# A change to a kernel

A Trainium2 kernel in raw Bass. Each change is traced through the code before it is run; then its result is given, and at the end why.

## The inputs

The reference program's inputs, by name, type and shape:

~~~text
x: float32 [12500, 32]
src: int32 [200000]
dst: int32 [200000]
edge_attr_16: float32 [200000, 16]
edge_attr_32: float32 [200000, 32]
L0_gnn_w: float32 [4, 32, 32]
L0_gnn_fc_w: float32 [1, 64]
L0_gnn_fc_b: float32 [1]
L0_gnn_bias: float32 [32]
L1_gnn_W1: float32 [32, 16]
L1_gnn_b1: float32 [16]
L1_gnn_W2: float32 [16, 32]
L1_gnn_b2: float32 [32]
L1_gnn_W3: float32 [32, 16]
L1_gnn_b3: float32 [16]
L1_gnn_W4: float32 [16, 32]
L1_gnn_b4: float32 [32]
L2_gnn_W1: float32 [80, 56]
L2_gnn_b1: float32 [56]
L2_gnn_W2: float32 [56, 32]
L2_gnn_b2: float32 [32]
L3_gnn_g: float32 [1, 32]
~~~

## The kernel

This version passes the check below. Parts that the changes do not touch are left out, as marked.

~~~python
import concourse.bass as bass
from concourse import mybir
from contextlib import ExitStack
f32 = mybir.dt.float32
bf16 = mybir.dt.bfloat16
i32 = mybir.dt.int32
ALU = mybir.AluOpType
ACT = mybir.ActivationFunctionType
AX = mybir.AxisListType
P = 128
N, E, F, HEADS, HID = 12500, 200000, 32, 4, 16
ATTR, MID = 16, 56
NJ = 100
NP_REAL = N // NJ
T = 1600
EP_REAL = E // T
N_PAD, E_PAD = P * NJ, P * T
TB = 32
NIT = T // (2 * TB)
CH = 8
STEPS = TB // CH
BIG = 3.4e38
MAGIC = 12582912.0
W_DS = 2 + ATTR + F
W_XA = HEADS + F
W_SS = 1 + W_XA + F
W_V = HEADS * F + HEADS + F
SPLITS = ((0, 112), (112, 125))
def hold(eng, sem, value, tick):
    eng.wait_ge(sem, value)
    eng.sem_inc(tick, 1)
class Build:
    def __init__(self, nc, a, out):
        self.nc, self.a, self.out, self.n, self.owned = nc, a, out, 0, {}
    def sb(self, ctx, name, shape, dt=f32):
        self.n += 1
        return ctx.enter_context(self.nc.sbuf_tensor(f"{name}_{self.n}", shape, dt))
    def ps(self, ctx, name, shape, dt=f32):
        self.n += 1
        return ctx.enter_context(self.nc.psum_tensor(f"{name}_{self.n}", shape, dt))
    def sem(self, ctx, name):
        self.n += 1
        s = self.nc.alloc_semaphore(f"{name}_{self.n}")
        if id(ctx) not in self.owned:
            self.owned[id(ctx)] = []
            ctx.callback(self.release, id(ctx))
        self.owned[id(ctx)].append(s)
        return s
    def release(self, key):
        self.nc.clear_and_free_semaphores(self.owned.pop(key))
        self.nc.all_engine_barrier()
    def dram(self, name, shape, dt=f32):
        return self.nc.dram_tensor(name, shape, dt, kind="Internal").ap()
    def setup(self, ctx):
        nc, a = self.nc, self.a
        sb = lambda name, shape, dt=f32: self.sb(ctx, name, shape, dt)
        self.irow = sb("irow", [P, P])
        self.ipart = sb("ipart", [P, 1])
        self.inode = sb("inode", [P, NJ])
        self.irow_b = sb("irow_b", [P, P], bf16)
        self.ident = sb("ident", [P, P])
        self.ident_b = sb("ident_b", [P, P], bf16)
        self.tri = sb("tri", [P, P])
# ... lines 64 to 71 stand in the diff
        self.s_v = self.dram("s_v", (E_PAD + 1, W_V))
        self.s_m = self.dram("s_m", (E_PAD + 1, HEADS))
        self.s_1 = self.dram("s_1", (E_PAD + 1, HID))
        self.s_1b = self.dram("s_1b", (E_PAD + 1, HID))
# ... lines 76 to 82 stand in the diff
                nc.gpsimd.iota(self.irow[:], [[1, P]], base=0, channel_multiplier=0,
                               allow_small_or_imprecise_dtypes=True)
                nc.gpsimd.iota(self.ipart[:], [[1, 1]], base=0, channel_multiplier=1,
                               allow_small_or_imprecise_dtypes=True)
                nc.gpsimd.iota(self.inode[:], [[1, NJ]], base=0, channel_multiplier=NJ,
                               allow_small_or_imprecise_dtypes=True)
                pool.drain().then_inc(s_io, 1)
            @block.vector
            def _(v):
# ... lines 92 to 96 left out
                v.drain().then_inc(s_ms, 1)
                v.wait_ge(s_io, 1)
# ... lines 99 to 103 left out
                v.wait_ge(s_in, 16 * 6)
                nc.vector.tensor_copy(self.edge[:, 0:T, :], ki[:])
            @block.sync
            def _(sp):
                sp.wait_ge(s_ms, 1)
                for lo, hi in SPLITS:
                    sp.dma_start(self.x[lo:hi], a["x"].rearrange("(p j) f -> p j f", j=NJ)[lo:hi]).then_inc(s_in, 16)
                    with nc.allow_non_contiguous_dma(reason="keys interleaved"):
                        for k, name in ((0, "dst"), (1, "src")):
                            sp.dma_start(ki[lo:hi, :, k], a[name].rearrange("(p t) -> p t", t=T)[lo:hi]).then_inc(s_in, 16)
                n = 0
# ... lines 115 to 174 stand in the diff
                    nc.vector.tensor_tensor(cnt[:], cnt[:], H[:, k, :], ALU.add)
                v.drain()
                nc.vector.tensor_tensor_scan(incl[:], self.ones[:, 0:NJ], cnt[:], 0.0, ALU.mult, ALU.add)
                v.drain().then_inc(s_rs, 1)
                v.wait_ge(s_pre, 1)
                nc.vector.tensor_tensor(start[:], incl[:], cnt[:], ALU.subtract)
# ... lines 181 to 188 left out
                nc.vector.tensor_scalar(t1[:], self.inode[:], float(E_PAD), None, ALU.add)
                nc.vector.scalar_tensor_tensor(t2[:], start[:], -1.0 - E_PAD, cnt[:], ALU.add, ALU.add)
                v.drain()
                nc.vector.tensor_tensor(start[:], start[:], t1[:], ALU.subtract)
                nc.vector.tensor_tensor(t2[:], t2[:], full[:], ALU.mult)
                v.drain()
                nc.vector.tensor_tensor(start[:], start[:], full[:], ALU.mult)
# ... lines 196 to 224 stand in the diff
            pT = self.ps(c, "pT", [P, CH, P], bf16)
# ... lines 226 to 233 stand in the diff
            s_pay = self.sem(c, "s_pay")
            extra = prepare(c)
            nload = loads(None, None, None, None, extra)
            block = c.enter_context(nc.Block())
            NS = 2 * STEPS
            target = rows
            @block.vector
            def _(v):
                def onehots(s, buf):
                    for k in range(CH):
                        t = s * CH + k
                        nc.vector.tensor_scalar(ohp[:, buf, k, :], self.irow_b[:], kb[:, 0, t:t + 1], None, ALU.is_equal)
# ... lines 246 to 288 stand in the diff
                    for k in range(CH):
                        mm = nc.tensor.transpose(pT[:, k, :], ohp[:, buf, k, :], self.ident_b[:])
# ... lines 291 to 319 stand in the diff
                    for s in range(NS):
                        h = s // STEPS
                        if s % STEPS == 0:
                            hold(pool, s_pay, i * 2 + h + 1, tick)
                        hold(pool, s_pos, i * NS + s + 1, tick)
# ... lines 325 to 328 left out
                for h in range(2):
                    pool.wait_ge(s_sc[h], NIT * TB * 16)
            @block.sync
            def _(sp):
                sp.wait_ge(s_prep, 1)
                for h in range(2):
                    loads(sp, 0, h, (pay, s_ld[h]), extra)
                with sp.Fori(0, NIT - 1) as i:
                    for h in range(2):
                        hold(sp, s_sc[h], (i + 1) * (TB * 16), tick)
# ... lines 339 to 349 stand in the diff
                    at = bass.ds((i * 2 + h) * TB, TB)
                    for lo, hi in SPLITS:
                        sp.dma_start(pay[lo:hi, h, :, 2:2 + ATTR], a16[lo:hi, at, :]).then_inc(done, 16)
                        sp.dma_start(pay[lo:hi, h, :, 2 + ATTR:W_DS], a32[lo:hi, at, :]).then_inc(done, 16)
# ... lines 354 to 360 stand in the diff
            "contm": self.sb(ctx, "contm", [P, T]),
            "fix": self.sb(ctx, "fix", [P, 1], i32),
            "w": self.sb(ctx, "w", [P, P]),
            "wm": self.sb(ctx, "wm", [P, P]),
        }
    def order(self, ctx, key, o=None):
        nc = self.nc
        o = o or self.order_tiles(ctx)
        with ExitStack() as c:
            prev = self.sb(c, "prev", [P, 1])
            last = self.sb(c, "lastk", [P, 1])
# ... lines 372 to 375 left out
            s_a, s_b, s_w, s_m = (self.sem(c, n_) for n_ in ("s_a", "s_b", "s_w", "s_m"))
            block = c.enter_context(nc.Block())
            @block.sync
            def _(sp):
                sp.wait_ge(s_a, 1)
                sp.dma_start(prev[1:P, :], last[0:P - 1, :]).then_inc(s_b, 16)
                sp.wait_ge(s_b, 16)
            @block.tensor
            def _(pe):
                pe.wait_ge(s_w, 1)
                nc.tensor.matmul(pw[:], wb[:], self.ident[:], start=True, stop=True).then_inc(s_m, 1)
            @block.vector
            def _(v):
                nc.vector.memset(prev[:], -1.0)
                nc.vector.tensor_copy(last[:], key[:, T - 1:T])
                v.drain().then_inc(s_a, 1)
# ... lines 392 to 394 left out
                v.wait_ge(s_b, 16)
# ... lines 396 to 413 left out
                v.wait_ge(s_m, 1)
# ... lines 415 to 420 left out
    def join(self, o, tail, W, s, is_max):
# ... lines 422 to 425 left out
        with ExitStack() as c:
# ... lines 427 to 432 left out
            s_t, s_s, s_b, s_g, s_r, s_o, s_d = (self.sem(c, n) for n in ("s_t", "s_s", "s_b", "s_g", "s_r", "s_o", "s_d"))
            block = c.enter_context(nc.Block())
            @block.tensor
            def _(pe):
                for k, (lo, hi) in enumerate(groups):
                    if k:
                        pe.wait_ge(s_d, k)
                    nc.tensor.transpose(pt[0:hi - lo, :], tail[:, lo:hi], self.ident[:]).then_inc(s_t, 1)
                    pe.wait_ge(s_s, k + 1)
                    nc.tensor.transpose(pb[:, 0:hi - lo], sT[0:hi - lo, 0:P], self.ident[0:hi - lo, 0:hi - lo]).then_inc(s_b, 1)
            @block.vector
            def _(v):
                nc.vector.memset(sT[:], neutral)
                v.drain()
                for k, (lo, hi) in enumerate(groups):
# ... lines 448 to 453 left out
                    v.wait_ge(s_b, k + 1)
# ... lines 455 to 460 left out
            def _(pool):
                nc.gpsimd.indirect_dma_start(row[:], None, s[:, :], bass.IndirectOffsetOnAxis(o["fix"][:, 0:1], 0)).then_inc(s_g, 16)
                pool.wait_ge(s_r, 1)
                nc.gpsimd.indirect_dma_start(s[:, :], bass.IndirectOffsetOnAxis(o["fix"][:, 0:1], 0), row[:], None).then_inc(s_o, 16)
                pool.wait_ge(s_o, 16)
    def fetch(self, s, idx, out):
        nc = self.nc
        with ExitStack() as c:
            s_g = self.sem(c, "s_g")
            block = c.enter_context(nc.Block())
            @block.gpsimd
            def _(pool):
                for j in range(NJ):
                    nc.gpsimd.indirect_dma_start(out[:, j, :], None, s[:, :], bass.IndirectOffsetOnAxis(idx[:, j:j + 1], 0)).then_inc(s_g, 16)
                pool.wait_ge(s_g, 16 * NJ)
    def spread(self, z, idx, rows, table=None):
        nc = self.nc
        with ExitStack() as c:
            s_g, s_t = self.sem(c, "s_g"), self.sem(c, "s_t")
# ... lines 480 to 485 stand in the diff
                    pool.wait_ge(s_g, 16 * NJ)
            @block.sync
            def _(sp):
                if table is not None:
                    sp.dma_start(table.rearrange("(p j) f -> p j f", j=NJ), rows[:]).then_inc(s_t, 16)
                    sp.wait_ge(s_t, 16)
    def first_rows(self, table, idx, out):
        nc = self.nc
        with ExitStack() as c:
            s_g = self.sem(c, "s_g")
            block = c.enter_context(nc.Block())
            @block.gpsimd
            def _(pool):
                nc.gpsimd.indirect_dma_start(out[:], None, table[:, :], bass.IndirectOffsetOnAxis(idx, 0)).then_inc(s_g, 16)
                pool.wait_ge(s_g, 16)
    def dense(self, src, J, K, M, weights, post):
        nc = self.nc
        G = NJ // J
        with ExitStack() as c:
# ... lines 505 to 507 left out
            s_t, s_c, s_m, s_p = (self.sem(c, n) for n in ("s_t", "s_c", "s_m", "s_p"))
            block = c.enter_context(nc.Block())
            @block.tensor
            def _(pe):
                for g in range(G + 1):
# ... lines 513 to 517 left out
                    if g >= 1:
# ... lines 519 to 521 left out
                        nc.tensor.matmul(po[(g - 1) % 2][:], xT[0:J * K, (g - 1) % 2, :], weights, start=True, stop=True).then_inc(s_m, 1)
            @block.scalar
            def _(act):
                for g in range(G):
                    act.wait_ge(s_t, g + 1)
                    if g >= 2:
                        act.wait_ge(s_m, g - 1)
                    nc.scalar.copy(xT[0:J * K, g % 2, :], pt[g % 2][0:J * K, :]).then_inc(s_c, 1)
            @block.vector
            def _(v):
                for g in range(G):
                    v.wait_ge(s_m, g + 1)
                    post(v, g, po[g % 2])
                    v.drain().then_inc(s_p, 1)
    def block_diagonal(self, ctx, w, K, M, J=4, transform=None):
        nc = self.nc
        wd = self.sb(ctx, "wd", [P, J * M])
        with ExitStack() as c:
            s_z, s_l = self.sem(c, "s_z"), self.sem(c, "s_l")
            block = c.enter_context(nc.Block())
            @block.vector
            def _(v):
                nc.vector.memset(wd[:], 0.0)
                v.drain().then_inc(s_z, 1)
            @block.sync
            def _(sp):
                sp.wait_ge(s_z, 1)
                for j in range(J):
                    sp.dma_start(wd[j * K:(j + 1) * K, j * M:(j + 1) * M], w).then_inc(s_l, 16)
                sp.wait_ge(s_l, 16 * J)
        return wd[0:J * K, :]
    def row_of(self, ctx, b, n, J=1):
        nc = self.nc
        t = self.sb(ctx, "bias", [P, J, n])
        with ExitStack() as c:
            s_l = self.sem(c, "s_l")
            block = c.enter_context(nc.Block())
            @block.sync
            def _(sp):
                for j in range(J):
                    sp.dma_start(t[:, j, :], b.rearrange("(o n) -> o n", o=1).to_broadcast([P, n])).then_inc(s_l, 16)
                sp.wait_ge(s_l, 16 * J)
        return t
    def norm(self, y):
        nc = self.nc
        with ExitStack() as c:
            m, q = self.sb(c, "m", [P, NJ]), self.sb(c, "q", [P, NJ])
            sq = self.sb(c, "sq", [P, NJ, F])
            s_v, s_q = self.sem(c, "s_v"), self.sem(c, "s_q")
# ... lines 571 to 591 left out
            def _(act):
                act.wait_ge(s_v, 1)
                nc.scalar.activation(q[:], q[:], ACT.Sqrt).then_inc(s_q, 1)
    def dst_order(self, ctx):
# ... lines 596 to 598 left out
        with ExitStack() as c:
            s_l = self.sem(c, "s_l")
            block = c.enter_context(nc.Block())
            @block.sync
            def _(sp):
                with nc.allow_non_contiguous_dma(reason="key columns of the sorted rows"):
                    sp.dma_start(self.edge[:, 0:T, :], self.ds.rearrange("(p t) w -> p t w", t=T)[:, :, 0:2]).then_inc(s_l, 16)
                sp.wait_ge(s_l, 16)
            @block.vector
            def _(v):
                v.wait_ge(s_l, 16)
                nc.vector.tensor_copy(self.src_i[:], self.edge[:, 0:T, 1])
                nc.vector.tensor_copy(self.key0_i[:], self.edge[:, 0:1, 0])
        return self.order(ctx, self.edge[:, 0:T, 0])
    def attention(self, d, first_d):
# ... lines 614 to 620 stand in the diff
                xa = self.sb(c, "xa", [P, NJ, W_XA])
                w_s = self.sb(c, "w_s", [F, HEADS, F])
                fc = self.sb(c, "fc", [F, 2 * F])
                fcb = self.sb(c, "fcb", [P, 1])
                pr = self.sb(c, "pr", [F, 2, HEADS, F])
                u = self.sb(c, "u", [F, 2 * HEADS])
                ud = self.sb(c, "ud", [P, 4 * 2 * HEADS])
                with ExitStack() as cc:
                    s_l, s_u, s_d = (self.sem(cc, n) for n in ("s_l", "s_u", "s_d"))
                    block = cc.enter_context(nc.Block())
                    @block.sync
                    def _(sp):
                        sp.dma_start(w_s[:], a["L0_gnn_w"].rearrange("h f o -> f h o")).then_inc(s_l, 16)
                        sp.dma_start(fc[:], a["L0_gnn_fc_w"].to_broadcast([F, 2 * F])).then_inc(s_l, 16)
                        sp.dma_start(fcb[:], a["L0_gnn_fc_b"].rearrange("(o n) -> o n", o=1).to_broadcast([P, 1])).then_inc(s_l, 16)
# ... lines 636 to 656 left out
            dsv = self.ds.rearrange("(p t) w -> p t w", t=T)
            def prepare(c):
# ... lines 659 to 663 left out
            def loads(sp, i, h, to, extra):
                if sp is not None:
# ... lines 666 to 668 left out
                    sp.dma_start(pay[:, h, :, 1 + W_XA:W_SS], dsv[:, at, 2 + ATTR:W_DS]).then_inc(done, 16)
                return 2
            def fill(v, i, h, pay, extra):
                zt, carry, cb = extra
                at = bass.ds((i * 2 + h) * TB, TB)
                nc.vector.tensor_copy(cb[:], d["cont"][:, at])
                nc.vector.tensor_copy(pay[:, h, :, 0], self.edge[:, at, 1])
                v.drain()
                for f in range(W_XA):
# ... lines 678 to 684 stand in the diff
            s = self.order_tiles(o_ctx)
            with ExitStack() as c:
                ka = self.sb(c, "ka", [P, T, 1 + HEADS])
                s_l = self.sem(c, "s_l")
                with ExitStack() as cc:
                    block = cc.enter_context(nc.Block())
                    @block.sync
                    def _(sp):
                        sp.dma_start(ka[:], ssv[:, :, 0:1 + HEADS]).then_inc(s_l, 16)
                        sp.wait_ge(s_l, 16)
                    @block.vector
                    def _(v):
                        v.wait_ge(s_l, 16)
                        nc.vector.tensor_copy(key0[:], ka[:, 0:1, 0])
                self.order(None, ka[:, :, 0], s)
                with ExitStack() as cc:
                    s_v, s_o = self.sem(cc, "s_v"), self.sem(cc, "s_o")
                    block = cc.enter_context(nc.Block())
                    @block.vector
                    def _(v):
                        for k in range(HEADS):
                            nc.vector.tensor_tensor_scan(ka[:, :, 1 + k], s["contm"][:], ka[:, :, 1 + k], -BIG, ALU.min, ALU.max)
                        v.drain().then_inc(s_v, 1)
                    @block.sync
                    def _(sp):
                        sp.wait_ge(s_v, 1)
                        sp.dma_start(self.s_m[0:E_PAD].rearrange("(p t) w -> p t w", t=T), ka[:, :, 1:1 + HEADS]).then_inc(s_o, 16)
                        sp.wait_ge(s_o, 16)
# ... lines 713 to 720 left out
                    def _(v):
                        nc.vector.tensor_tensor(mx[:], mx[:], ab[:, :, 0:HEADS], ALU.add)
                        v.drain()
                        nc.vector.scalar_tensor_tensor(ab[:, :, HEADS:], mx[:], 0.2, mx[:], ALU.mult, ALU.max)
# ... lines 725 to 732 left out
    def attention_edges(self, s, tail, key0, e_d, ssv):
# ... lines 734 to 736 left out
        with ExitStack() as c:
# ... lines 738 to 740 left out
            V = self.sb(c, "V", [P, 2, TB, W_V])
# ... lines 742 to 745 left out
            s_ld = [self.sem(c, "s_ld") for _ in range(2)]
            s_st = [self.sem(c, "s_st") for _ in range(2)]
            s_e, s_p, s_r, s_v, tick = (self.sem(c, n) for n in ("s_e", "s_p", "s_r", "s_v", "tick"))
# ... lines 749 to 779 left out
            def _(act):
                with act.Fori(0, NIT) as i:
                    for h in range(2):
                        hold(act, s_e, i * 2 + h + 1, tick)
                        nc.scalar.activation(p[:, h], e[:, h], ACT.Exp).then_inc(s_p, 1)
# ... lines 785 to 817 left out
                def _(sp):
                    sp.dma_start(w[:], a["L0_gnn_w"].rearrange("h f o -> (h f) o")).then_inc(s_l, 16)
# ... lines 820 to 841 left out
    def gather_sum(self, d, y_d, s_dram, tail):
        nc = self.nc
        sv = s_dram[0:E_PAD].rearrange("(p t) w -> p t w", t=T)
        with ExitStack() as c:
            buf = self.sb(c, "buf", [P, 2, TB, HID])
# ... lines 847 to 854 left out
            def _(act):
                with act.Fori(0, NIT) as i:
                    for h in range(2):
                        hold(act, s_free[h], i + 1, tick)
                        nc.scalar.copy(idx[:, h, :], self.src_i[:, bass.ds((i * 2 + h) * TB, TB)]).then_inc(s_i, 1)
            @block.gpsimd
            def _(pool):
                with pool.Fori(0, NIT) as i:
                    for h in range(2):
                        hold(pool, s_i, i * 2 + h + 1, tick)
                        for t in range(TB):
                            nc.gpsimd.indirect_dma_start(buf[:, h, t, :], None, y_d[:, :],
                                                         bass.IndirectOffsetOnAxis(idx[:, h, t:t + 1], 0)).then_inc(s_g[h], 16)
# ... lines 868 to 915 left out
                    def _(v):
                        nc.vector.tensor_tensor(h[:], h[:], y[:], ALU.add)
                        v.drain()
                        nc.vector.tensor_tensor(h[:], h[:], b_in[:].to_broadcast([P, NJ, HID]), ALU.add)
                        v.drain()
                        nc.vector.tensor_scalar(h[:], h[:], 0.0, None, ALU.max)
# ... lines 922 to 935 left out
    def edge_mlp(self, d, first_d, last_d):
        nc, a = self.nc, self.a
        D = 2 * F + ATTR
        with ExitStack() as top:
# ... lines 940 to 943 left out
            dsv = self.ds.rearrange("(p t) w -> p t w", t=T)
            sv = self.s_2[0:E_PAD].rearrange("(p t) w -> p t w", t=T)
            with ExitStack() as c:
# ... lines 947 to 951 left out
                V = self.sb(c, "V", [P, 2, TB, F])
# ... lines 953 to 957 left out
                pT = [self.ps(c, "pT", [D, 4 * P]) for _ in range(2)]
# ... lines 959 to 961 left out
                with ExitStack() as cc:
                    s_m, s_l = self.sem(cc, "s_m"), self.sem(cc, "s_l")
                    block = cc.enter_context(nc.Block())
                    @block.vector
                    def _(v):
                        nc.vector.memset(w1[:], 0.0)
                        nc.vector.memset(b1[:], 1.0)
                        nc.vector.memset(tail[:], -BIG)
                        v.drain().then_inc(s_m, 1)
# ... lines 971 to 983 left out
                s_i, s_f, s_T, s_c, s_1, s_h, s_2, s_y, s_v, s_free, s_z, tick = (self.sem(c, n) for n in names)
# ... lines 985 to 1010 left out
                def _(pool):
                    with pool.Fori(0, NIT) as i:
                        for h in range(2):
                            hold(pool, s_i, i * 2 + h + 1, tick)
                            for t in range(TB):
                                nc.gpsimd.indirect_dma_start(et[:, h, t, 0:F], None, x_d[:, :],
                                                             bass.IndirectOffsetOnAxis(idx[:, h, t:t + 1], 0)).then_inc(s_g[h], 16)
                @block.vector
                def _(v):
# ... lines 1020 to 1028 left out
                    with v.Fori(0, NIT) as i:
# ... lines 1030 to 1036 left out
                        for h in range(2):
                            for q in range(NQ):
                                hold(v, s_z, (i * 2 + h) * NQ + q + 1, tick)
                                nc.vector.scalar_tensor_tensor(hT[:, q % 2, :], zT[:, q % 2, :], 0.01, zT[:, q % 2, :],
                                                               ALU.mult, ALU.max).then_inc(s_h, 1)
# ... lines 1042 to 1050 left out
                def _(pe):
                    with pe.Fori(0, NIT) as i:
                        for h in range(2):
                            hold(pe, s_g[h], (i + 1) * (16 * TB), tick)
                            hold(pe, s_f, i * 2 + h + 1, tick)
                            for q in range(NQ + 2):
                                n = (i * 2 + h) * NQ
                                if q < NQ:
                                    for k in range(4):
                                        mm = nc.tensor.transpose(pT[q % 2][:, k * P:(k + 1) * P], et[:, h, 4 * q + k, :], self.ident[:])
                                    mm.then_inc(s_T, 1)
# ... lines 1062 to 1064 left out
                                if q >= 2:
# ... lines 1066 to 1068 left out
                                    for k in range(4):
                                        mm = nc.tensor.matmul(p2[:, 4 * (q - 2) + k, :], hT[:, (q - 2) % 2, k * P:(k + 1) * P], w2[:],
                                                              start=True, stop=True)
                            mm.then_inc(s_2, 1)
                            hold(pe, s_y, i * 2 + h + 1, tick)
                @block.scalar
                def _(act):
                    with act.Fori(0, NIT) as i:
                        for h in range(2):
                            n = (i * 2 + h) * NQ
                            for q in range(NQ + 1):
                                if q < NQ:
                                    hold(act, s_T, n + q + 1, tick)
                                    nc.scalar.copy(eT[:, q % 2, :], pT[q % 2][:]).then_inc(s_c, 1)
                                if q >= 1:
                                    hold(act, s_1, n + q, tick)
                                    nc.scalar.activation(zT[:, (q - 1) % 2, :], p1[(q - 1) % 2][:], ACT.Identity,
                                                         bias=b1[0:MID + 1, 0:1]).then_inc(s_z, 1)
                            hold(act, s_2, i * 2 + h + 1, tick)
                            for k in range(2):
                                o = slice(k * TB // 2, (k + 1) * TB // 2)
                                last = nc.scalar.copy(V[:, h, o, :], p2[:, o, :])
                            last.then_inc(s_y, 1)
# ... lines 1092 to 1098 left out
                    def _(v):
                        nc.vector.tensor_tensor(y[:], y[:], self.x[:], ALU.max)
                        v.drain()
                        nc.vector.tensor_tensor(y[:], y[:], self.x[:], ALU.add)
                self.norm(y)
    def finish(self):
        nc = self.nc
        with ExitStack() as c:
# ... lines 1107 to 1110 left out
                def _(v):
                    nc.vector.tensor_tensor(y[:], self.x[:], self.edge_sum[:], ALU.add)
            self.norm(y)
            s_o = self.sem(c, "s_o")
            block = c.enter_context(nc.Block())
            @block.sync
            def _(sp):
                for lo, hi in SPLITS:
                    sp.dma_start(self.out.rearrange("(p j) f -> p j f", j=NJ)[lo:hi], self.x[lo:hi]).then_inc(s_o, 16)
# ... lines 1120 to 1125 stand in the diff
            self.sort_by_dst(first_d, last_d)
            d = self.dst_order(top)
            self.attention(d, first_d)
            self.gin(d, last_d)
            self.edge_mlp(d, first_d, last_d)
            self.finish()
_INS = ["x", "src", "dst", "edge_attr_16", "edge_attr_32", "L0_gnn_w", "L0_gnn_fc_w", "L0_gnn_fc_b", "L0_gnn_bias",
# ... lines 1133 to 1148 left out
~~~

## The check

Each version is built for the chip and then run in the instruction-level simulator with its race detector on. The run must end, and the outputs must be finite and agree with the reference within bounds. A version can fail by a data race, a semaphore race, a deadlock, NaN or inf, wrong values, a read of memory that it has not written, or a refusal by the build. The simulator fills memory that was never written with NaN and refuses most reads of bytes that still belong to an earlier tile.

## Change 1, to the kernel above

~~~diff
--- before.py
+++ after.py
@@ -64,8 +64,8 @@
         self.tri_b = sb("tri_b", [P, P], bf16)
         self.ones = sb("ones", [P, P])
         self.x = sb("x", [P, NJ, F])
-        self.zero = sb("zero", [P, 1600])
-        self.edge = sb("edge", [P, T + CH, 2])
+        self.zero = sb("zero", [P, T // 2])
+        self.edge = sb("edge", [P, T + 2 * CH, 2])
         self.z_x = self.dram("z_x", (E_PAD + N_PAD, W_XA))
         self.z_e = self.dram("z_e", (E_PAD + N_PAD, 2 * HEADS))
         self.z_2 = self.dram("z_2", (E_PAD + N_PAD, F))
@@ -76,7 +76,8 @@
         self.s_2 = self.dram("s_2", (E_PAD + 1, F))
         with ExitStack() as c:
             ki = self.sb(c, "ki", [P, T, 2], i32)
-            s_in, s_z, s_io, s_ms = (self.sem(c, n) for n in ("s_in", "s_z", "s_io", "s_ms"))
+            s_in, s_io, s_ms = (self.sem(c, n) for n in ("s_in", "s_io", "s_ms"))
+            self.s_z = self.sem(ctx, "s_z")
             block = c.enter_context(nc.Block())
             @block.gpsimd
             def _(pool):
@@ -115,60 +116,57 @@
                 for z in (self.z_x, self.z_e, self.z_2):
                     w = z.shape[1]
                     rows = z[0:E_PAD].rearrange("(p t) w -> p (t w)", p=P)
-                    for k in range(w):
-                        sp.dma_start(rows[:, k * T:(k + 1) * T], self.zero[:]).then_inc(s_z, 16)
+                    for k in range(2 * w):
+                        sp.dma_start(rows[:, k * T // 2:(k + 1) * T // 2], self.zero[:]).then_inc(self.s_z, 16)
                         n += 1
                 for s in (self.s_v, self.s_m, self.s_1, self.s_1b, self.s_2):
-                    sp.dma_start(s[E_PAD:E_PAD + 1, :], self.zero[0:1, 0:s.shape[1]]).then_inc(s_z, 16)
+                    sp.dma_start(s[E_PAD:E_PAD + 1, :], self.zero[0:1, 0:s.shape[1]]).then_inc(self.s_z, 16)
                     n += 1
-                sp.wait_ge(s_z, 16 * n)
-                sp.wait_ge(s_in, 16 * 6)
-    def csr(self, ctx, which, first=None, last=None):
-        nc = self.nc
-        kp = self.sb(ctx, "kp", [P, T + CH])
-        kj = self.sb(ctx, "kj", [P, T + CH])
-        C = self.sb(ctx, "C", [P, CH, NJ])
-        first = first or self.sb(ctx, "first", [P, NJ], i32)
-        last = last or self.sb(ctx, "last", [P, NJ], i32)
+                self.zeroed = 16 * n
+    def csr(self, ctx, digits, which, C, first, last):
+        nc = self.nc
+        kp, kj = digits
         with ExitStack() as c:
             H = self.sb(c, "H", [P, CH, NJ])
             cnt, incl, start, full, t1, t2 = (self.sb(c, n, [P, NJ]) for n in ("cnt", "incl", "start", "full", "t1", "t2"))
-            kb = self.sb(c, "kb", [P, 2, 2 * TB])
+            kbp = self.sb(c, "kbp", [P, 2 * TB])
+            kbj = self.sb(c, "kbj", [P, 2 * TB])
             ohp = self.sb(c, "ohp", [P, 2, CH, P], bf16)
             ohj = self.sb(c, "ohj", [P, 2, CH, P], bf16)
             Hp = self.ps(c, "Hp", [P, 2, CH, P])
             pre = self.ps(c, "pre", [P, 1])
-            s_oh, s_h, s_rs, s_pre, tick = (self.sem(c, n) for n in ("s_oh", "s_h", "s_rs", "s_pre", "tick"))
+            names = ("s_dig", "s_kp", "s_oj", "s_op", "s_mm", "s_add", "s_rs", "s_pre", "tick")
+            s_dig, s_kp, s_oj, s_op, s_mm, s_add, s_rs, s_pre, tick = (self.sem(c, n) for n in names)
             block = c.enter_context(nc.Block())
             NS = 2 * STEPS
+            GS = NS // 2
             @block.vector
             def _(v):
                 key = self.edge[:, :, which]
                 nc.vector.memset(H[:], 0.0)
+                nc.vector.memset(Hp[:, 1], 0.0)
                 nc.vector.tensor_scalar(kp[:], key, 1.0 / NJ, -0.495, ALU.mult, ALU.add)
                 v.drain()
                 nc.vector.tensor_scalar(kp[:], kp[:], MAGIC, MAGIC, ALU.add, ALU.subtract)
-                v.drain()
+                v.drain().then_inc(s_dig, 1)
                 nc.vector.scalar_tensor_tensor(kj[:], kp[:], -float(NJ), key, ALU.mult, ALU.add)
                 v.drain()
-                v.sem_inc(s_h, 1)
                 with v.Fori(0, NIT) as i:
-                    nc.vector.tensor_copy(kb[:, 0, :], kp[:, bass.ds(i * 2 * TB, 2 * TB)])
-                    nc.vector.tensor_copy(kb[:, 1, :], kj[:, bass.ds(i * 2 * TB, 2 * TB)])
+                    nc.vector.tensor_copy(kbj[:], kj[:, bass.ds(i * 2 * TB, 2 * TB)])
                     v.drain()
                     for s in range(NS):
+                        hold(v, s_mm, i * NS + s + 1, tick)
                         for k in range(CH):
-                            t = s * CH + k
-                            nc.vector.tensor_scalar(ohp[:, s % 2, k, :], self.irow_b[:], kb[:, 0, t:t + 1], None, ALU.is_equal)
-                            nc.vector.tensor_scalar(ohj[:, s % 2, k, 0:NJ], self.irow_b[:, 0:NJ], kb[:, 1, t:t + 1], None, ALU.is_equal)
-                        v.drain().then_inc(s_oh, 1)
-                        hold(v, s_h, i * NS + s + 1, tick)
-                        if s > 0:
-                            nc.vector.tensor_tensor(H[:], H[:], Hp[:, (s - 1) % 2, :, 0:NJ], ALU.add)
-                            v.drain()
-                    hold(v, s_h, i * NS + NS + 1, tick)
-                    nc.vector.tensor_tensor(H[:], H[:], Hp[:, (NS - 1) % 2, :, 0:NJ], ALU.add)
+                            oh = nc.vector.tensor_scalar(ohj[:, s % 2, k, 0:NJ], self.irow_b[:, 0:NJ],
+                                                         kbj[:, s * CH + k:s * CH + k + 1], None, ALU.is_equal)
+                        oh.then_inc(s_oj, 1)
+                        if s % GS == 1:
+                            nc.vector.tensor_tensor(H[:], H[:], Hp[:, (s // GS + 1) % 2, :, 0:NJ], ALU.add)
+                            v.drain().then_inc(s_add, 1)
                     v.drain()
+                v.wait_ge(s_mm, NIT * NS + 2)
+                nc.vector.tensor_tensor(H[:], H[:], Hp[:, 1, :, 0:NJ], ALU.add)
+                v.drain()
                 nc.vector.tensor_tensor(cnt[:], H[:, 0, :], H[:, 1, :], ALU.add)
                 for k in range(2, CH):
                     v.drain()
@@ -196,29 +194,47 @@
                 nc.vector.tensor_scalar(last[:], t2[:], float(E_PAD), None, ALU.add)
                 v.drain()
                 nc.vector.tensor_tensor(first[:], start[:], t1[:], ALU.add)
+            @block.gpsimd
+            def _(pool):
+                pool.wait_ge(s_dig, 1)
+                with pool.Fori(0, NIT) as i:
+                    hold(pool, s_mm, i * NS + 1, tick)
+                    nc.gpsimd.tensor_copy(kbp[:], kp[:, bass.ds(i * 2 * TB, 2 * TB)]).then_inc(s_kp, 1)
+                    hold(pool, s_kp, i + 1, tick)
+                    for s in range(NS):
+                        hold(pool, s_mm, i * NS + s + 1, tick)
+                        for k in range(CH):
+                            oh = nc.gpsimd.tensor_scalar(ohp[:, s % 2, k, :], self.irow_b[:], kbp[:, s * CH + k:s * CH + k + 1], None, ALU.is_equal)
+                        oh.then_inc(s_op, 1)
             @block.tensor
             def _(pe):
+                pe.sem_inc(s_mm, 1)
+                pe.sem_inc(s_mm, 1)
+                pe.sem_inc(s_add, 1)
                 with pe.Fori(0, NIT) as i:
                     for s in range(NS):
-                        hold(pe, s_oh, i * NS + s + 1, tick)
+                        hold(pe, s_oj, i * NS + s + 1, tick)
+                        hold(pe, s_op, i * NS + s + 1, tick)
+                        if s % GS == 0:
+                            hold(pe, s_add, i * 2 + s // GS + 1, tick)
                         for k in range(CH):
-                            mm = nc.tensor.matmul(Hp[:, s % 2, k, 0:NJ], ohp[:, s % 2, k, :], ohj[:, s % 2, k, 0:NJ],
-                                                  start=True, stop=True)
-                        mm.then_inc(s_h, 1)
+                            mm = nc.tensor.matmul(Hp[:, s // GS, k, 0:NJ], ohp[:, s % 2, k, :], ohj[:, s % 2, k, 0:NJ],
+                                                  start=(s % GS == 0 and k % 4 == 0), stop=(s % GS == GS - 1),
+                                                  skip_group_check=True)
+                        mm.then_inc(s_mm, 1)
                 pe.wait_ge(s_rs, 1)
                 nc.tensor.matmul(pre[:], self.tri[:], incl[:, NJ - 1:NJ], start=True, stop=True).then_inc(s_pre, 1)
-        return kp, kj, C, first, last
     def sort(self, digits, C, W, rows, prepare, loads, fill):
         nc = self.nc
         kp, kj = digits
         with ExitStack() as c:
             pay = self.sb(c, "pay", [P, 2, TB, W])
             pos = self.sb(c, "pos", [P, 2, TB], i32)
-            kb = self.sb(c, "kb", [P, 2, 2 * TB + CH])
-            ohp = self.sb(c, "ohp", [P, 2, CH, P], bf16)
-            ohj = self.sb(c, "ohj", [P, 2, CH, P], bf16)
-            ohT = self.sb(c, "ohT", [P, CH, P])
-            ohTb = self.sb(c, "ohTb", [P, CH, P], bf16)
+            kb = self.sb(c, "kb", [P, 2, 2 * TB + 2 * CH])
+            ohp = self.sb(c, "ohp", [P, 4, CH, P], bf16)
+            ohj = self.sb(c, "ohj", [P, 4, CH, P], bf16)
+            ohT = self.sb(c, "ohT", [P, 2, CH, P])
+            ohTb = self.sb(c, "ohTb", [P, 2, CH, P], bf16)
             Lm = self.sb(c, "Lm", [P, CH, P], bf16)
             g = self.sb(c, "g", [P, CH, NJ])
             posf = self.sb(c, "posf", [P, CH])
@@ -226,8 +242,8 @@
             pS = self.ps(c, "pS", [P, CH, P])
             pD = self.ps(c, "pD", [P, CH, P])
             pG = self.ps(c, "pG", [P, CH, P])
-            names = ("s_oh", "s_T", "s_cp", "s_S", "s_L", "s_G", "s_C", "s_pos", "tick", "s_pre")
-            s_oh, s_T, s_cp, s_S, s_L, s_G, s_C, s_pos, tick, s_prep = (self.sem(c, n) for n in names)
+            names = ("s_oh", "s_T", "s_cp", "s_S", "s_L", "s_G", "s_C", "s_D", "s_pos", "tick", "s_pre")
+            s_oh, s_T, s_cp, s_S, s_L, s_G, s_C, s_D, s_pos, tick, s_prep = (self.sem(c, n) for n in names)
             s_ld = [self.sem(c, "s_ld") for _ in range(2)]
             s_sc = [self.sem(c, "s_sc") for _ in range(2)]
             s_free = [self.sem(c, "s_free") for _ in range(2)]
@@ -246,43 +262,47 @@
                         nc.vector.tensor_scalar(ohj[:, buf, k, 0:NJ], self.irow_b[:, 0:NJ], kb[:, 1, t:t + 1], None, ALU.is_equal)
                     v.drain().then_inc(s_oh, 1)
                 nc.vector.memset(pay[:], 0.0)
-                nc.vector.tensor_copy(kb[:, 0, 0:CH], kp[:, 0:CH])
-                nc.vector.tensor_copy(kb[:, 1, 0:CH], kj[:, 0:CH])
+                nc.vector.tensor_copy(kb[:, 0, 0:2 * CH], kp[:, 0:2 * CH])
+                nc.vector.tensor_copy(kb[:, 1, 0:2 * CH], kj[:, 0:2 * CH])
                 v.drain().then_inc(s_prep, 1)
                 onehots(0, 0)
+                onehots(1, 1)
+                v.drain()
                 with v.Fori(0, NIT) as i:
-                    nc.vector.tensor_copy(kb[:, 0, :], kp[:, bass.ds(i * 2 * TB, 2 * TB + CH)])
-                    nc.vector.tensor_copy(kb[:, 1, :], kj[:, bass.ds(i * 2 * TB, 2 * TB + CH)])
-                    v.drain()
+                    nc.vector.tensor_copy(kb[:, 0, :], kp[:, bass.ds(i * 2 * TB, 2 * TB + 2 * CH)])
+                    nc.vector.tensor_copy(kb[:, 1, :], kj[:, bass.ds(i * 2 * TB, 2 * TB + 2 * CH)])
                     for s in range(NS):
                         h = s // STEPS
                         if s % STEPS == 0:
                             hold(v, s_ld[h], (i + 1) * (16 * nload), tick)
+                            v.drain()
                             fill(v, i, h, pay, extra)
                             v.drain().then_inc(s_pay, 1)
                         hold(v, s_S, i * NS + s + 1, tick)
-                        nc.vector.tensor_tensor(Lm[:], pS[:], self.tri_b[:].unsqueeze(1).to_broadcast([P, CH, P]), ALU.mult)
-                        v.drain().then_inc(s_L, 1)
-                        onehots(s + 1, (s + 1) % 2)
+                        nc.vector.tensor_tensor(Lm[:], pS[:], self.tri_b[:].unsqueeze(1).to_broadcast([P, CH, P]), ALU.mult).then_inc(s_L, 1)
+                        onehots(s + 2, (s + 2) % 4)
                         hold(v, s_G, i * NS + s + 1, tick)
-                        nc.vector.tensor_tensor(g[:], pG[:, :, 0:NJ], ohj[:, s % 2, :, 0:NJ], ALU.mult)
-                        nc.vector.tensor_tensor(C[:], C[:], pD[:, :, 0:NJ], ALU.add)
-                        v.drain().then_inc(s_C, 1)
+                        hold(v, s_D, i * NS + s + 1, tick)
+                        nc.vector.tensor_tensor(C[:], C[:], pD[:, :, 0:NJ], ALU.add).then_inc(s_C, 1)
+                        nc.vector.tensor_tensor(g[:], pG[:, :, 0:NJ], ohj[:, s % 4, :, 0:NJ], ALU.mult)
+                        v.drain()
                         nc.vector.tensor_reduce(posf[:], g[:], AX.X, ALU.add)
                         v.drain()
                         o = (s % STEPS) * CH
                         nc.vector.tensor_copy(pos[:, h, o:o + CH], posf[:]).then_inc(s_pos, 1)
+                    v.drain()
             @block.scalar
             def _(act):
-                def copies():
-                    nc.scalar.copy(ohT[:], pT[:])
-                    nc.scalar.copy(ohTb[:], pT[:]).then_inc(s_cp, 1)
-                act.wait_ge(s_T, 1)
-                copies()
+                def copies(buf):
+                    nc.scalar.copy(ohTb[:, buf], pT[:])
+                    nc.scalar.copy(ohT[:, buf], pT[:]).then_inc(s_cp, 1)
+                for n in range(2):
+                    act.wait_ge(s_T, n + 1)
+                    copies(n)
                 with act.Fori(0, NIT) as i:
                     for s in range(NS):
-                        hold(act, s_T, i * NS + s + 2, tick)
-                        copies()
+                        hold(act, s_T, i * NS + s + 3, tick)
+                        copies(s % 2)
             @block.tensor
             def _(pe):
                 def turn(buf):
@@ -291,29 +311,32 @@
                     mm.then_inc(s_T, 1)
                 def pairs(buf):
                     for k in range(CH):
-                        nc.tensor.matmul(pS[:, k, :], ohTb[:, k, :], ohTb[:, k, :], start=True, stop=True)
+                        mm = nc.tensor.matmul(pS[:, k, :], ohTb[:, buf, k, :], ohTb[:, buf, k, :], start=True, stop=True)
+                    mm.then_inc(s_S, 1)
                 def counts(buf):
                     for k in range(CH):
                         mm = nc.tensor.matmul(pD[:, k, 0:NJ], ohp[:, buf, k, :], ohj[:, buf, k, 0:NJ], start=True, stop=True)
-                    mm.then_inc(s_S, 1)
+                    mm.then_inc(s_D, 1)
                 pe.wait_ge(s_oh, 1)
                 turn(0)
                 pe.wait_ge(s_cp, 1)
                 pairs(0)
                 counts(0)
+                pe.wait_ge(s_oh, 2)
+                turn(1)
                 with pe.Fori(0, NIT) as i:
                     for s in range(NS):
                         hold(pe, s_L, i * NS + s + 1, tick)
                         for k in range(CH):
-                            nc.tensor.matmul(pG[:, k, 0:NJ], ohT[:, k, :], C[:, k, :], start=True, stop=False)
-                            mm = nc.tensor.matmul(pG[:, k, 0:NJ], Lm[:, k, :], ohj[:, s % 2, k, 0:NJ], start=False, stop=True)
+                            nc.tensor.matmul(pG[:, k, 0:NJ], ohT[:, s % 2, k, :], C[:, k, :], start=True, stop=False)
+                            mm = nc.tensor.matmul(pG[:, k, 0:NJ], Lm[:, k, :], ohj[:, s % 4, k, 0:NJ], start=False, stop=True)
                         mm.then_inc(s_G, 1)
-                        hold(pe, s_oh, i * NS + s + 2, tick)
-                        turn((s + 1) % 2)
                         hold(pe, s_cp, i * NS + s + 2, tick)
                         pairs((s + 1) % 2)
                         hold(pe, s_C, i * NS + s + 1, tick)
-                        counts((s + 1) % 2)
+                        counts((s + 1) % 4)
+                        hold(pe, s_oh, i * NS + s + 3, tick)
+                        turn((s + 2) % 4)
             @block.gpsimd
             def _(pool):
                 with pool.Fori(0, NIT) as i:
@@ -339,11 +362,16 @@
                         loads(sp, i + 1, h, (pay, s_ld[h]), extra)
     def sort_by_dst(self, first_d, last_d):
         nc, a = self.nc, self.a
-        with ExitStack() as c:
-            kp, kj, C, _, _ = self.csr(c, 0, first_d, last_d)
-            self.ds = self.dram("ds", (E_PAD, W_DS))
-            a16 = a["edge_attr_16"].rearrange("(p t) f -> p t f", t=T)
-            a32 = a["edge_attr_32"].rearrange("(p t) f -> p t f", t=T)
+        self.ds = self.dram("ds", (E_PAD, W_DS))
+        a16 = a["edge_attr_16"].rearrange("(p t) f -> p t f", t=T)
+        a32 = a["edge_attr_32"].rearrange("(p t) f -> p t f", t=T)
+        dsv = self.ds.rearrange("(p t) w -> p t w", t=T)
+        with ExitStack() as c:
+            digits = [self.sb(c, n, [P, T + 2 * CH]) for n in ("kp", "kj")]
+            C = self.sb(c, "C", [P, CH, NJ])
+            falls = self.sb(c, "falls", [P, 1], i32)
+            self.lay_down(falls, dsv, a16, a32)
+            self.csr(c, digits, 0, C, first_d, last_d)
             def loads(sp, i, h, to, extra):
                 if sp is not None:
                     pay, done = to
@@ -354,7 +382,60 @@
                 return 4
             def fill(v, i, h, pay, extra):
                 nc.vector.tensor_copy(pay[:, h, :, 0:2], self.edge[:, bass.ds((i * 2 + h) * TB, TB), :])
-            self.sort((kp, kj), C, W_DS, self.ds, lambda c: None, loads, fill)
+            self.laid_down()
+            unsorted = nc.values_load(falls[0:1, 0:1], min_val=0, max_val=E_PAD)
+            with nc.If(unsorted > 0):
+                self.sort(digits, C, W_DS, self.ds, lambda c: None, loads, fill)
+    def lay_down(self, falls, dsv, a16, a32):
+        nc = self.nc
+        self.s_lay = self.sem(self.top, "s_lay")
+        with ExitStack() as c:
+            prev, last, n = (self.sb(c, k, [P, 1]) for k in ("prev", "lastk", "n"))
+            lt = self.sb(c, "lt", [P, T])
+            pn = self.ps(c, "pn", [P, 1])
+            s_a, s_b, s_n, s_m = (self.sem(c, k) for k in ("s_a", "s_b", "s_n", "s_m"))
+            block = c.enter_context(nc.Block())
+            @block.vector
+            def _(v):
+                key = self.edge[:, 0:T, 0]
+                nc.vector.memset(prev[:], -1.0)
+                nc.vector.tensor_copy(last[:], key[:, T - 1:T])
+                v.drain().then_inc(s_a, 1)
+                nc.vector.tensor_tensor(lt[:, 1:T], key[:, 1:T], key[:, 0:T - 1], ALU.is_lt)
+                v.wait_ge(s_b, 16)
+                nc.vector.tensor_tensor(lt[:, 0:1], key[:, 0:1], prev[:], ALU.is_lt)
+                v.drain()
+                nc.vector.reduce_sum(n[:], lt[:], AX.X)
+                v.drain().then_inc(s_n, 1)
+                v.wait_ge(s_m, 1)
+                nc.vector.tensor_copy(falls[:], pn[:])
+            @block.tensor
+            def _(pe):
+                pe.wait_ge(s_n, 1)
+                nc.tensor.matmul(pn[:], self.ones[:], n[:], start=True, stop=True).then_inc(s_m, 1)
+            @block.sync
+            def _(sp):
+                sp.wait_ge(s_a, 1)
+                sp.dma_start(prev[1:P, :], last[0:P - 1, :]).then_inc(s_b, 16)
+                sp.wait_ge(s_b, 16)
+            @block.scalar
+            def _(act):
+                pads = self.ds[E:E_PAD].rearrange("a w -> (a w)").rearrange("(p c) -> p c", p=P)
+                piece = pads.shape[1] // 3
+                for k in range(3):
+                    act.dma_start(pads[:, k * piece:(k + 1) * piece], self.zero[:, 0:piece]).then_inc(self.s_lay, 16)
+                act.wait_ge(self.s_lay, 48)
+                with nc.allow_non_contiguous_dma(reason="key columns"):
+                    act.dma_start(dsv[:, :, 0:2], self.edge[:, 0:T, :]).then_inc(self.s_lay, 16)
+                for lo, hi in SPLITS:
+                    act.dma_start(dsv[lo:hi, :, 2:2 + ATTR], a16[lo:hi]).then_inc(self.s_lay, 16)
+                    act.dma_start(dsv[lo:hi, :, 2 + ATTR:W_DS], a32[lo:hi]).then_inc(self.s_lay, 16)
+    def laid_down(self):
+        nc = self.nc
+        with nc.Block() as block:
+            @block.sync
+            def _(sp):
+                sp.wait_ge(self.s_lay, 16 * 8)
     def order_tiles(self, ctx):
         return {
             "cont": self.sb(ctx, "cont", [P, T]),
@@ -480,6 +561,8 @@
             block = c.enter_context(nc.Block())
             @block.gpsimd
             def _(pool):
+                if z is not None:
+                    pool.wait_ge(self.s_z, self.zeroed)
                 for j in range(NJ if z is not None else 0):
                     nc.gpsimd.indirect_dma_start(z[:, :], bass.IndirectOffsetOnAxis(idx[:, j:j + 1], 0), rows[:, j, :], None).then_inc(s_g, 16)
                 if z is not None:
@@ -614,7 +697,11 @@
         nc, a = self.nc, self.a
         with ExitStack() as top:
             ab = self.sb(top, "ab", [P, NJ, 2 * HEADS])
-            kp, kj, C, first_s, last_s = self.csr(top, 1)
+            first_s, last_s = (self.sb(top, n, [P, NJ], i32) for n in ("first_s", "last_s"))
+            sorting = top.enter_context(ExitStack())
+            digits = [self.sb(sorting, n, [P, T + 2 * CH]) for n in ("kp", "kj")]
+            C = self.sb(sorting, "C", [P, CH, NJ])
+            self.csr(sorting, digits, 1, C, first_s, last_s)
             self.ss = self.dram("ss", (E_PAD, W_SS))
             xa_d = self.dram("xa_d", (N_PAD, W_XA))
             with ExitStack() as c:
@@ -678,7 +765,8 @@
                     nc.vector.tensor_tensor_scan(pay[:, h, :, 1 + f], cb[:], zt[:, h, :, f], carry[:, f:f + 1], ALU.mult, ALU.add)
                 v.drain()
                 nc.vector.tensor_copy(carry[:], pay[:, h, TB - 1, 1:1 + W_XA])
-            self.sort((kp, kj), C, W_SS, self.ss, prepare, loads, fill)
+            self.sort(digits, C, W_SS, self.ss, prepare, loads, fill)
+            sorting.close()
             o_ctx = top.enter_context(ExitStack())
             ssv = self.ss.rearrange("(p t) w -> p t w", t=T)
             key0 = self.sb(o_ctx, "key0", [P, 1], i32)
@@ -1120,6 +1208,7 @@
                 sp.wait_ge(s_o, 32)
     def program(self):
         with ExitStack() as top:
+            self.top = top
             self.setup(top)
             self.edge_sum = self.sb(top, "edge_sum", [P, NJ, F])
             first_d, last_d = self.sb(top, "first_d", [P, NJ], i32), self.sb(top, "last_d", [P, NJ], i32)
~~~

### Trace

1. Inventory of the hunks, in order.
- Setup: `zero` is [P, 800], `edge` [P, T+16, 2]. `s_z` moves to `ctx`. There are 2w zeroing DMAs per table, and the waits on `s_z` and `s_in` at SP's end go.
- `csr`: tiles are passed in. `kb` splits into `kbp` and `kbj`, GpSimd builds `ohp`, and `Hp` accumulates over four steps in PSUM. New semaphores: `s_dig, s_kp, s_oj, s_op, s_mm, s_add`.
- `sort`: `ohp`/`ohj` have 4 buffers, `ohT`/`ohTb` 2, and one-hots run two steps ahead. `s_S` splits into `s_S` and `s_D`.
- `sort_by_dst`: `lay_down`, `laid_down`, `values_load`, `If`.
- `spread`: wait on `self.s_z`. `attention`: tiles under `sorting`, closed after the sort. `program`: `self.top`.

2. Setup sizes. `rows[:, k*T//2:(k+1)*T//2]` is 800 columns, as `zero` is. n = 2·(36+8+32)+5 = 157, so `zeroed` = 2512. The one-row fills need at most W_V = 164 columns. Does `s_in` get cleared with DMAs in flight? The vector engine still runs `v.wait_ge(s_in, 16 * 6)`, so all six have landed before the block ends. `zero` and `s_z` live on `top`. The `zero` memset is gated by SP's `s_ms` wait.

3. Who waits for zeroing before use? `pool.wait_ge(self.s_z, self.zeroed)` precedes the scatter into z and covers all 157 DMAs, the pad rows of `s_v, s_m, s_1, s_1b, s_2` included. The call sites of `spread` are left out. The tables it fills must be scattered before their rows are read, so the wait falls early in attention.

4. `csr` PSUM. `Hp` is 2·8·128·4 = 8 KiB, four banks; each half has two, k 0-3 and k 4-7. With NS = 8 and GS = 4, `start` is set at s = 0 and 4 for k = 0 and 4. Does a missing `start` at k = 1..3 add onto old data? The Trainium skill's PSUM page says a starting matmul clears the bits of the whole 2 KiB bank, and a later one without it overwrites where bits are clear. k = 0 clears for 1..3, and k = 4 clears for 5..7. Steps 1..3 then add. The columns are disjoint, so the sums are right.

5. `csr` counts. PE primes `s_mm` = 2 and `s_add` = 1; after m steps `s_mm` = m+2. The vector engine at s waits for 8i+s+1, hence steps up to 8i+s-2 are done and `ohj[s%2]` is free. GpSimd waits for the same value for `ohp`.
- i=0, s=1: adds half 1, zeroed by `memset(Hp[:, 1], 0.0)`; `s_add` = 2.
- s=5: waits for 6, so steps 0..3 are done; adds half 0; `s_add` = 3.
- i=1, s=1: waits for 10, so step 7 is done; adds half 1; `s_add` = 4.
- The last half: `v.wait_ge(s_mm, NIT * NS + 2)` = 202, all 200 steps.
PE at s=0 needs 2i+1 and at s=4 needs 2i+2: exactly the adds that free that half. Vector and PE are therefore never in the same bank.

6. Can different increments meet PE's wait `s_add` >= 1? The vector engine's first `s_add` increment needs only `s_mm` >= 2, so it is not ordered after `pe.sem_inc(s_add, 1)`. PE's own increment precedes its wait in program order, so that wait holds whatever the vector engine does, and nothing depends on it beyond the priming. The wait for 2 needs both. No wrong release follows, though a strict detector could object to the unordered pair.

7. `kbp` on GpSimd. The read after write is closed by `hold(pool, s_kp, i + 1, tick)`. Rewriting at i=1 waits for `s_mm` >= 9, steps 0..6; the reads of step 7 precede only in Pool order. Is that a write-after-read hazard? The Trainium skill's GPSIMD page says each core handles its own 16 partitions and starts N+1 after its own share of N; both instructions use the same partitions per core. The hazard does not exist across cores. `kp` is published by `v.drain().then_inc(s_dig, 1)` and not rewritten. All GpSimd operands are SBUF. The vector engine's `kbj` has a drain after the copy and one at the loop end.

8. `sort` ranges. The largest index is (7+2)·8+7 = 79 of 80; the last trip reads kp up to 1536+80 = 1616 = T+16. Buffer (s+2)%4 runs on across trips, since 8%4 = 0. PSUM: pT takes 1 bank and pS, pD, pG two each, 7 in all, unchanged.

9. `sort`, with n the global step.
- Vector: waits `s_S` n+1, writes Lm (the reader G(n-1) was closed by `s_G` n), makes one-hots n+2 (`s_oh` n+3), then waits `s_G` and `s_D` n+1, adds C (`s_C` n+1), computes g.
- PE: `s_L` n+1, G(n); `s_cp` n+2, pairs(n+1); `s_C` n+1, counts(n+1); `s_oh` n+3, turn(n+2).
- ACT: `s_T` n+3, copies n+2.
n=0: PE's prologue gives `s_T` 2, `s_S` 1, `s_D` 1. Each wait is met by an earlier event; no cycle appears for n = 0, 7 or 199.

10. Reuse in `sort`. One-hots n+2 replace step n-2, whose counts and G finished before `s_D` n and `s_G` n-1. ACT's buffer n%2 was last read by pairs(n) and G(n), both before turn(n+2) on PE, whose matmuls complete in program order. pT is rewritten by turn(n+2) only after `s_cp` n+2. pS is rewritten after `s_L` n+1, pD after `s_C` n+1. pG is rewritten after `s_L` n+2, which follows the read by g and its drain. C is written after G(n) and read by G(n+1) after `s_C`. These all close.

11. Same-engine order in `sort`. The kb copies are followed at s=0 by `v.drain()` before `fill`, and one-hots read kb after it. posf is read by the pos copy and rewritten after the drain inside `onehots`.

12. `lay_down`. Pad rows: 4800·50/128 = 1875 elements, three pieces of 625, within 800. `act.wait_ge(self.s_lay, 48)` orders them before the key columns, which overlap them. The attribute DMAs stay in partitions under 125 and in columns 2..49, disjoint from pads and keys. The total is 3+1+4 = 8, matching `16 * 8`. The key DMA has 128·1600/16 = 12800 runs per engine, under 65,535. `lt` is written in columns 1..T-1 and then 0, drained, then reduced. `prev` is a memset, then the SP DMA after `s_a`. `self.ones` times n sums falls on every partition, and falls <= E_PAD.

13. The branch. Zero falls means the edges are already in dst order, so `ds` as laid down is a valid sort; otherwise all engines enter the sort, whose scatter follows `laid_down`. Semaphore clears and barriers inside the branch are met by every engine or none. `edge` is not rewritten before `laid_down`.

14. Attention. `sorting` holds only tiles, and its last readers are in the finished sort. `first_s`, `last_s` and `ab` were allocated before it. Whether omitted lines use the narrower `zero` or allocate on `top` in between cannot be seen. Sort's growth is about 14 KiB, with `zero` smaller.

15. Weighing. No printed line gives a failure. The riskiest new access is the shared accumulation in `Hp`, closed by `hold(pe, s_add, i * 2 + s // GS + 1, tick)` and the bank-aligned start flags. Residual doubt sits on the `s_add` priming, the `kbp` rewrite and the branch. The forecast is a pass.

Verdict before the run: it passes the check (chance of passing: 73 in 100).

### Result

The version failed with a data race.

~~~text
RaceCondition: Single-core race (core 0)
WRITE(kbp_42) without proper synchronization with prior op READ(kbp_42) which is Pool instruction #67, but this WRITE is only synchronized with Pool instructions through #66.
Prior Instruction I-623 :  PL TensorScalarPtr out=[dt.bfloat16@ohp_44_set+1024:[[2048, 128], [1, 128]]] in=[dt.bfloat16@irow_b_4_set:[[128, 128], [1, 128]], dt.float32@kbp_42_set+56:[[64, 128], [1, 1]]] op0=AluOpType.is_equal reverse0=False op1=AluOpType.bypass reverse1=False apply_transpose=False is_tensor_scalar_addr=False is_scalar_tensor_tensor=False is_tensor_tensor_scan=False negate_second_output=False 
Current Instruction I-524 :  PL TensorCopy out=[dt.float32@kbp_42_set:[[64, 128], [1, 64]]] in=[dt.float32@kp_21_set:R[Pool_tmp_531][[1616, 128], [1, 64]]]  update:S[s_kp_49]++1
~~~

## Trying a fix

The message sets Pool's `kbp` copy (I-524) against Pool's read #67 (I-623); the copy is synchronized only through #66. Read offsets 56 of `kbp` and 1024 of `ohp` are s=7, k=0. The added `hold(pool, s_mm, i * NS + 1, tick)` sets it off: at i=1 it asks for 9, and after m steps `s_mm` is m+2, so steps 0 to 6 are covered, step 7 not. Step 7 of the trace has this count but accepts Pool order; the check requires a wait or an explicit drain. A repair must cover step 7: 8i+2 does, since PE's step waits for `s_op`. A wait on `s_op` would also do; this changes one number. Trace step 6's pair is also unordered: the vector engine's first `s_add` increment follows neither PE's priming nor its wait. Priming `s_add` first orders it.

~~~diff
--- before.py
+++ after.py
@@ -199,5 +199,5 @@
                 pool.wait_ge(s_dig, 1)
                 with pool.Fori(0, NIT) as i:
-                    hold(pool, s_mm, i * NS + 1, tick)
+                    hold(pool, s_mm, i * NS + 2, tick)
                     nc.gpsimd.tensor_copy(kbp[:], kp[:, bass.ds(i * 2 * TB, 2 * TB)]).then_inc(s_kp, 1)
                     hold(pool, s_kp, i + 1, tick)
@@ -209,7 +209,7 @@
             @block.tensor
             def _(pe):
+                pe.sem_inc(s_add, 1)
                 pe.sem_inc(s_mm, 1)
                 pe.sem_inc(s_mm, 1)
-                pe.sem_inc(s_add, 1)
                 with pe.Fori(0, NIT) as i:
                     for s in range(NS):
~~~

At i=1 the copy waits for 10, so all eight steps and their `kbp` reads are done; at i=0 the two primings supply 2. No cycle arises, because the earlier trip's steps need nothing from the later copy. With `s_add` primed first, the vector engine's increment after `s_mm` >= 2 follows it. No space is added. The run stopped in the counting loop, so the sort, the branch and left-out lines may still hide a fault. Chance of passing: 77 in 100.

The patched version passed the check.

The run confirms that the wait for `i * NS + 2` closes the reported race; the patched version was not run on a chip. It orders more than needed: the reload now also waits for step 7's matmuls, where `s_op` at `i * NS` would cover the reads, so that overlap goes. The `s_add` hunk was not tested alone. No run reported the `s_add` pair, although it was unordered: the vector engine's first increment followed neither PE's priming nor its wait. It could not release PE wrongly, since PE's own priming always meets that wait.

## Why change 1 failed

The checker does not take Pool issue order as ordering a write after a read. Before the change the vector engine reloaded `kb` behind a `v.drain()` at each trip's end.

On a chip (not run) harm is unlikely. Both instructions start at partition 0, so each Q7 core rewrites only bytes it read itself, and the Trainium skill's GPSIMD page has a core start N+1 after finishing its own share of N.

The trace in hindsight. Step 7 reached the exact place and the right count, then closed it with "The hazard does not exist across cores". That answers a question about the silicon. The check is the simulator's race detector, and it was assumed without test that the detector accepts order on one queue.

The printed code pointed the other way. Directly after the copy stands `hold(pool, s_kp, i + 1, tick)`, a semaphore wait of Pool on its own increment, and the vector engine has a `v.drain()` at the end of each trip before `kbj` is rewritten. The Pool loop has no such drain.

Step 15's "No printed line gives a failure" was false: the printed `hold(pool, s_mm, i * NS + 1, tick)` stops one step short. The step then called the `Hp` accumulation the riskiest access and left the `kbp` rewrite as residual doubt, beside the `s_add` priming, on which no run reported a fault.

To carry over. When a GpSimd loop reloads, with no drain before the reload, a tile that its own last step reads, compute which step's reads the wait before the reload proves finished; they must include the reads of the previous trip's last step, because this detector does not accept Pool issue order for the write after read.
